# Layer 1 input projections and biases regrouped so that, after the opening half-body, each PSUM bank is filled within one half-body

A Trainium2 kernel in raw Bass, reviewed for correctness before it was run.

## The reference

~~~python
import numpy as np
import jax
import jax.numpy as jnp
def _softmax(x, axis=-1):
    return jax.nn.softmax(x, axis=axis)
def _gelu(x):
    return jax.nn.gelu(x, approximate=True)
def _silu(x):
    return jax.nn.silu(x)
def _sigmoid(x):
    return jax.nn.sigmoid(x)
def _layernorm(x, axis=-1, eps=1e-05):
    m = jnp.mean(x, axis=axis, keepdims=True)
    v = jnp.var(x, axis=axis, keepdims=True)
    return (x - m) / jnp.sqrt(v + eps)
def _scatter_add(tgt, idx, src, axis=0):
    return tgt.at[idx].add(src)
def _segment_sum(src, seg, n):
    return jax.ops.segment_sum(src, seg, n)
kernel_name = 'mk_cond_resid_d2_seqx_r8_c2f0b0'
def setup_inputs(seed: int=0):
    np.random.seed(seed)
    _w = jnp.asarray
    def _rec_inputs():
        import jax
        import jax.numpy as jnp
        _rk = jax.random.key(seed)
        x = -0.000125 + 0.9999 * jax.random.normal(jax.random.fold_in(_rk, 1), (32, 128, 128), jnp.float32)
        _lenS = 128 - jax.random.randint(jax.random.fold_in(_rk, 7), (32,), 0, max(1, 128 // 4) + 1, jnp.int32)
        _lenS2 = 128 - jax.random.randint(jax.random.fold_in(_rk, 8), (32,), 0, max(1, 128 // 4) + 1, jnp.int32)
        cond_1024 = -0.00493535 + 1.00056 * jax.random.normal(jax.random.fold_in(_rk, 11), (32, 128), jnp.float32)
        return (x, cond_1024)
    x, cond_1024 = _rec_inputs()
    def _L0_cond_setup():
        import jax, jax.numpy as jnp
        import numpy as np
        import math
        N, T, D, H = (64, 64, 128, 128)
        key = jax.random.key(seed)
        k1, k2, k3, k4 = jax.random.split(key, 4)
        x = jax.random.normal(k1, (N, T, D), dtype=jnp.float32)
        h0 = jax.random.normal(k2, (N, H), dtype=jnp.float32)
        Wx = jax.random.normal(k3, (D, 4 * H), dtype=jnp.float32) / math.sqrt(D)
        Wh = jax.random.normal(k4, (H, 4 * H), dtype=jnp.float32) / math.sqrt(H)
        b = jnp.zeros((4 * H,), dtype=jnp.float32)
        return {'x': x, 'h0': h0, 'Wx': Wx, 'Wh': Wh, 'b': b}
    _L0_cond_all = _L0_cond_setup()
    _L0_cond_in = {k: v for k, v in _L0_cond_all.items() if k in ('Wx', 'Wh', 'b')}
    del _L0_cond_all
    def _L1_cond_setup():
        import jax, jax.numpy as jnp
        from jax import lax
        import numpy as np
        B, T, U = (64, 64, 128)
        key = jax.random.key(seed)
        k1, k2, k3 = jax.random.split(key, 3)
        x = jax.random.normal(k1, (B, T, U), dtype=jnp.float32)
        h0 = jax.random.normal(k2, (B, U), dtype=jnp.float32)
        limit = float(np.sqrt(6.0 / (2 * U + 2 * U)))
        weight = jax.random.uniform(k3, (2 * U, 2 * U), minval=-limit, maxval=limit, dtype=jnp.float32)
        bias = jnp.zeros((2 * U,), dtype=jnp.float32)
        return {'x': x, 'h0': h0, 'weight': weight, 'bias': bias}
    _L1_cond_all = _L1_cond_setup()
    _L1_cond_in = {k: v for k, v in _L1_cond_all.items() if k in ('weight', 'bias')}
    del _L1_cond_all
    return {'x': x, 'cond_1024': cond_1024, 'L0_cond_Wx': _L0_cond_in['Wx'], 'L0_cond_Wh': _L0_cond_in['Wh'], 'L0_cond_b': _L0_cond_in['b'], 'L1_cond_weight': _L1_cond_in['weight'], 'L1_cond_bias': _L1_cond_in['bias']}
def reference(x, cond_1024, L0_cond_Wx, L0_cond_Wh, L0_cond_b, L1_cond_weight, L1_cond_bias):
    import jax
    import jax.numpy as jnp
    def _L0_cond_ref(x, h0, Wx, Wh, b):
        import jax, jax.numpy as jnp
        import numpy as np
        import math
        N, T, D, H = (64, 64, 128, 128)
        Hdim = h0.shape[1]
        xW = jnp.einsum('ntd,dg->ntg', x, Wx) + b
        def step(carry, xw_t):
            prev_h, prev_c = carry
            a = xw_t + prev_h @ Wh
            i = jax.nn.sigmoid(a[:, :Hdim])
            f = jax.nn.sigmoid(a[:, Hdim:2 * Hdim])
            o = jax.nn.sigmoid(a[:, 2 * Hdim:3 * Hdim])
            g = jnp.tanh(a[:, 3 * Hdim:])
            next_c = f * prev_c + i * g
            next_h = o * jnp.tanh(next_c)
            return ((next_h, next_c), next_h)
        c0 = jnp.zeros_like(h0)
        _, hs = jax.lax.scan(step, (h0, c0), jnp.swapaxes(xW, 0, 1))
        return jnp.swapaxes(hs, 0, 1)
    def _L1_cond_ref(x, h0, weight, bias):
        import jax, jax.numpy as jnp
        from jax import lax
        import numpy as np
        B, T, U = (64, 64, 128)
        units = h0.shape[-1]
        def step(h, xt):
            cell_inputs = jnp.concatenate([xt, h], axis=-1)
            m = cell_inputs @ weight + bias
            g_act = m[:, :units]
            c_act = m[:, units:]
            c = jnp.tanh(c_act)
            g = jax.nn.sigmoid(g_act + 1.0)
            h_new = g * h + (1.0 - g) * c
            return (h_new, h_new)
        xs = jnp.swapaxes(x, 0, 1)
        _, ys = lax.scan(step, h0, xs)
        return jnp.swapaxes(ys, 0, 1)
    x = x + _L0_cond_ref(x, cond_1024, L0_cond_Wx, L0_cond_Wh, L0_cond_b)
    x = x + _L1_cond_ref(x, cond_1024, L1_cond_weight, L1_cond_bias)
    return x
_drawn_inputs = setup_inputs
def setup_inputs(seed=0):
    import zlib
    import numpy as np
    out = dict(_drawn_inputs(seed))
    spreads = {'L0_cond_b': (0.0, 0.1), 'L1_cond_bias': (0.0, 0.1)}
    factors = {}
    for name, (base, spread) in spreads.items():
        noise = np.random.default_rng([zlib.crc32(name.encode()), seed]).standard_normal(out[name].shape)
        drawn = base * np.exp(spread * noise) if base else spread * noise
        out[name] = jnp.asarray(drawn.astype(out[name].dtype))
    for name, factor in factors.items():
        out[name] = (out[name] * factor).astype(out[name].dtype)
    return out
~~~

## The kernel before

This version passed the check below.

~~~python
import concourse.bass as bass
from concourse import mybir
from contextlib import ExitStack
F32 = mybir.dt.float32
F16 = mybir.dt.float16
BF16 = mybir.dt.bfloat16
ALU = mybir.AluOpType
ACT = mybir.ActivationFunctionType
P = 128
N = 32
T = 128
GS = 8
HS = 4
HALVES = T // HS
BODY = 16
SLOTS = BODY // HS
CHUNKS = SLOTS + 2
RING = 8
PARTS = 4
QUADRANT = 32
ONE_ROW = 3 * QUADRANT
GATE_F, GATE_I, GATE_G, GATE_O = range(4)
NG = 4
BEGIN = (1, 3, 5, 7)
EARLY_GATES = (GATE_G, GATE_O, GATE_I)
LIFT = 64.0
FP16_MAX = 65504.0
WARM = 13
def two_layer_recurrence(nc, xt, early_in, wh, w_forget, b, w1, out_t):
    xt_h = xt.rearrange("d (g c) -> g d c", g=HALVES)
    out_h = out_t.rearrange("d (g c) -> g d c", g=HALVES)
    ctx = ExitStack()
    with ctx:
        def sb(name, shape, dt=F32):
            return ctx.enter_context(nc.sbuf_tensor(name, shape, dt))
        def bank(name):
            return ctx.enter_context(nc.psum_tensor(name, [P, 512], F32))
        def sem(name):
            return ctx.enter_context(nc.semaphore(name))
        early = sb("early", [P, N + 3 * P + CHUNKS * HS * N])
        condT, xT = early[:, 3 * P:3 * P + N], early[:, 3 * P + N:]
        wx_s = {q: early[:, at * P:(at + 1) * P] for at, q in enumerate(EARLY_GATES)}
        w_f = sb("w_f", [P, 2 * P])
        wh_raw = sb("wh_raw", [P, 3 * P])
        wh_rest = sb("wh_rest", [P, 3 * P])
        wh_third = sb("wh_third", [P, 3 * P], BF16)
        wh_scaled = sb("wh_scaled", [P, 3 * P])
        wh_fp16 = sb("wh_fp16", [P, 3 * P], F16)
        w1_raw = sb("w1_raw", [P, 2, 2 * P])
        w1x_gate = sb("w1x_gate", [P, P])
        w1x_scaled = sb("w1x_scaled", [P, 2 * P])
        w1x_rest = sb("w1x_rest", [P, 2 * P])
        w1x_third = sb("w1x_third", [P, 2 * P], BF16)
        w1x_fp16 = sb("w1x_fp16", [P, 2 * P], F16)
        w1h_scaled = sb("w1h_scaled", [P, 2 * P])
        bias_rows = sb("bias_rows", [NG + 2, P])
        bias_rest = sb("bias_rest", [NG + 2, P])
        bias_lhs = sb("bias_lhs", [P, P], BF16)
        pick_sum = sb("pick_sum", [P, NG + 2])
        pick = sb("pick", [P, NG + 2], BF16)
        ident = sb("ident", [P, P])
        blank = sb("blank", [P, SLOTS])
        cond_half = sb("cond_half", [P, N])
        hT = sb("hT", [P, RING, N])
        h_high = sb("h_high", [P, PARTS, N], F16)
        h_low = sb("h_low", [P, PARTS, N], F16)
        scan_add = sb("scan_add", [P, N, 2])
        cell_kept = sb("cell_kept", [P, N])
        out_gate = sb("out_gate", [P, N])
        acts1 = sb("acts1", [P, 3, RING, N])
        pair1 = sb("pair1", [P, 2, N])
        x1T = sb("x1T", [P, RING, N])
        outT = sb("outT", [P, SLOTS, HS * N])
        last = sb("last", [P, 4, N])
        gate_banks = [bank(f"gate_{name}") for name in "figo"]
        cell_bank, act_bank = bank("cell_bank"), bank("act_bank")
        cell = cell_bank[:, 0:2 * N].rearrange("p (n two) -> p n two", two=2)
        tanh_c = act_bank[:, 0:N]
        spare = GS * N
        forget = gate_banks[GATE_F][:, spare:spare + N]
        scan_mul = act_bank[:, N:3 * N].rearrange("p (n two) -> p n two", two=2)
        a1 = [bank(f"a1_{i}") for i in range(2)]
        last_candidate = gate_banks[GATE_G][:, 0:N]
        x_in = [sem(f"x_in{i}") for i in range(CHUNKS)]
        ahead_used = sem("ahead_used")
        w_f_in, wh_in, w1x_in, w1h_in = sem("w_f_in"), sem("wh_in"), sem("w1x_in"), sem("w1h_in")
        b_in = sem("b_in")
        out_free = [sem(f"out_free{i}") for i in range(SLOTS)]
        ident_zero, ident_ready = sem("ident_zero"), sem("ident_ready")
        pick_step, pick_ready, bias_ready = sem("pick_step"), sem("pick_ready"), sem("bias_ready")
        zeros_ready = sem("zeros_ready")
        wh_split, wh_scaled_ready, fp16_ready = sem("wh_split"), sem("wh_scaled_ready"), sem("fp16_ready")
        half_ready = sem("half_ready")
        w1_gate_ready, w1_scaled, w1_split = [sem(f"w1_{n}") for n in ("gate_ready", "scaled", "split")]
        f_summed, i_summed, g_summed, o_summed = [sem(f"{n}_summed") for n in "figo"]
        o_ready = sem("o_ready")
        f_ready, tanh_c_ready, cell_ready = sem("f_ready"), sem("tanh_c_ready"), sem("cell_ready")
        scan_in_ready = sem("scan_in_ready")
        high_ready, h_ready, low_ready = sem("high_ready"), sem("h_ready"), sem("low_ready")
        a1_summed, acts1_ready = sem("a1_summed"), sem("acts1_ready")
        pair1_ready = sem("pair1_ready")
        u_ready = sem("u_ready")
        x1_ready, out_ready = sem("x1_ready"), sem("out_ready")
        last_step, last_half = sem("last_step"), sem("last_half")
        block = ctx.enter_context(nc.Block())
        def upper(ap):
            return ap.bitcast(BF16).rearrange("p (n two) -> p n two", two=2)[:, :, 1]
        def parts_of(scaled, rest, third, q):
            columns = slice(q * P, (q + 1) * P)
            return upper(scaled[:, columns]), upper(rest[:, columns]), third[:, columns]
        def u_of(j):
            return acts1[:, 1, j % RING, :]
        def gate_step(q, j):
            k = (j - BEGIN[q]) % GS
            return gate_banks[q][:, k * N:(k + 1) * N]
        def a1_step(j):
            o = (j + HS) % GS * 2 * N
            return a1[(j + HS) // GS % 2][:, o:o + 2 * N]
        def schedule(body):
            for s0 in range(0, T, BODY):
                body(s0, s0 == 0, s0 == T - BODY)
        @block.gpsimd
        def _(pool):
            nc.gpsimd.memset(ident[:, :], 0.0).then_inc(ident_zero, 1)
            pool.wait_ge(ident_zero, 1)
            nc.gpsimd.affine_select(out=ident[:, :], in_=ident[:, :], compare_op=ALU.not_equal, fill=1.0,
                                    base=0, pattern=[[-1, P]], channel_multiplier=1).then_inc(ident_ready, 1)
            pool.wait_ge(x_in[0], 16)
            nc.gpsimd.tensor_scalar(cond_half[:, :], condT[:, :], 0.5, None, ALU.mult).then_inc(half_ready, 1)
            nc.gpsimd.tensor_scalar(u_of(RING - 1), condT[:, :], 2.0, None, ALU.mult).then_inc(u_ready, 1)
            pool.wait_ge(wh_split, 4)
            for q in range(2):
                columns = slice(q * P, (q + 1) * P)
                pool.wait_ge(w1_scaled, q + 1)
                nc.gpsimd.tensor_tensor(w1x_rest[:, columns], w1x_scaled[:, columns], upper(w1x_scaled[:, columns]),
                                        ALU.subtract).then_inc(w1_split, 1)
            pool.wait_ge(w1_split, 2)
            pool.wait_ge(fp16_ready, 2)
            nc.gpsimd.tensor_tensor(w1x_third[:, :], w1x_rest[:, :], upper(w1x_rest[:, :]),
                                    ALU.subtract).then_inc(w1_split, 1)
        @block.sync
        def _(sp):
            def load_x(h, chunk):
                sp.dma_start(xT[:, chunk * HS * N:(chunk + 1) * HS * N], xt_h[h]).then_inc(x_in[chunk], 16)
            def store(h, slot):
                sp.wait_ge(out_ready, h + 1)
                sp.dma_start(out_h[h], outT[:, slot, :]).then_inc(out_free[slot], 16)
            sp.dma_start(early[:, 0:3 * P + N + HS * N], early_in).then_inc(x_in[0], 16)
            load_x(1, 1)
            sp.dma_start(w1_raw[:, 0, :], w1[:, 0:2 * P]).then_inc(w1x_in, 16)
            sp.dma_start(w_f[:, :], w_forget).then_inc(w_f_in, 16)
            sp.dma_start(w1_raw[:, 1, :], w1[:, 2 * P:4 * P]).then_inc(w1h_in, 16)
            load_x(2, 2)
            load_x(3, 3)
            for ahead in range(2):
                load_x(SLOTS + ahead, SLOTS + ahead)
            def body(b, load, load_ahead, last=False):
                for c in range(SLOTS):
                    h = SLOTS * b + c
                    if load_ahead and c == SLOTS - 1:
                        sp.wait_ge(ahead_used, b + 1)
                        for ahead in range(2):
                            load_x(SLOTS * (b + 2) + ahead, SLOTS + ahead)
                    if load:
                        sp.wait_ge(x1_ready, h + 1)
                        load_x(h + SLOTS, c)
                    if last and c == SLOTS - 1:
                        o = (HS - 1) * N
                        sp.wait_ge(out_ready, HALVES)
                        sp.dma_start(out_h[h][:, 0:o], outT[:, c, 0:o]).then_inc(last_half, 16)
                        sp.wait_ge(out_ready, HALVES + 1)
                        sp.dma_start(out_h[h][:, o:], outT[:, c, o:]).then_inc(out_free[c], 16)
                    else:
                        store(h, c)
            body(0, True, True)
            with sp.Fori(1, T // BODY - 2) as b_reg:
                body(b_reg, True, True)
            body(T // BODY - 2, True, False)
            body(T // BODY - 1, False, False, True)
            for slot in range(SLOTS):
                sp.wait_ge(out_free[slot], 16 * (1 + HALVES // SLOTS))
            sp.wait_ge(last_half, 16)
        @block.tensor
        def _(pe):
            def project0(q, first, steps, begins=True):
                k = (first - BEGIN[q]) % GS
                weights = w_f[:, 0:P] if q == GATE_F else wx_s[q]
                return nc.tensor.matmul(gate_banks[q][:, k * N:(k + steps) * N], weights,
                                        xT[:, first * N:(first + steps) * N], start=begins, stop=False,
                                        skip_group_check=True)
            def bias0(q, first, steps=GS, begins=False):
                k = (first - BEGIN[q]) % GS
                nc.tensor.matmul(gate_banks[q][:, k * N:(k + steps) * N], bias_lhs[:, :],
                                 pick[:, q:q + 1].to_broadcast([P, steps * N]),
                                 start=begins, stop=False, skip_group_check=True)
            def half1(first):
                o = (first + HS) % GS * 2 * N
                return a1[(first + HS) // GS % 2][:, o:o + HS * 2 * N].rearrange("p (t g n) -> p t g n", t=HS, g=2)
            def project1(q, first, begins=False):
                weights = w1x_gate[:, :] if q == 0 else w1_raw[:, 0, P:2 * P]
                nc.tensor.matmul(half1(first)[:, :, q, :], weights,
                                 xT[:, first * N:(first + HS) * N].rearrange("p (t n) -> p t n", t=HS),
                                 start=begins, stop=False, skip_group_check=True)
            def bias1(first, begins=False):
                nc.tensor.matmul(half1(first), bias_lhs[:, :],
                                 pick[:, NG:NG + 2].unsqueeze(1).unsqueeze(3).to_broadcast([P, HS, 2, N]),
                                 start=begins, stop=False, skip_group_check=True)
            def first_state(q, done):
                nc.tensor.matmul(gate_step(q, 0), wh_raw[:, (q - 1) * P:q * P], condT,
                                 start=False, stop=True, skip_group_check=True).then_inc(done, 1)
            def forget_sum(j):
                nc.tensor.matmul(gate_step(GATE_F, j), w_f[:, P:2 * P],
                                 hT[:, (j - 1) % RING, :], start=False, stop=True,
                                 skip_group_check=True).then_inc(f_summed, 1)
            def high(q, j):
                for weights in parts_of(wh_scaled, wh_rest, wh_third, q - 1):
                    nc.tensor.matmul(gate_step(q, j), weights, h_high[:, (j - 1) % PARTS, :],
                                     start=False, stop=False, skip_group_check=True)
            def low(q, j, done):
                nc.tensor.matmul(gate_step(q, j), wh_fp16[:, (q - 1) * P:q * P], h_low[:, (j - 1) % PARTS, :],
                                 start=False, stop=True, skip_group_check=True).then_inc(done, 1)
            def layer1_input(j):
                for q in range(2):
                    to = a1_step(j)[:, q * N:(q + 1) * N]
                    for weights in parts_of(w1x_scaled, w1x_rest, w1x_third, q):
                        nc.tensor.matmul(to, weights, h_high[:, j % PARTS, :],
                                         start=False, stop=False, skip_group_check=True)
                    mm = nc.tensor.matmul(to, w1x_fp16[:, q * P:(q + 1) * P], h_low[:, j % PARTS, :],
                                          start=False, stop=False, skip_group_check=True)
                return mm
            def layer1_first():
                pe.wait_ge(half_ready, 1)
                pe.wait_ge(w1h_in, 16)
                for q, state in ((0, cond_half[:, :]), (1, condT)):
                    nc.tensor.matmul(a1_step(0)[:, q * N:(q + 1) * N], w1_raw[:, 1, q * P:(q + 1) * P],
                                     state, start=q == 0, stop=False, skip_group_check=True)
            def input_whole(j, gate, candidate):
                for to, weights in ((candidate, w1_raw[:, 0, P:2 * P]), (gate, w1x_gate[:, :])):
                    mm = nc.tensor.matmul(to, weights, hT[:, j % RING, :], start=False, stop=False,
                                          skip_group_check=True)
                return mm
            def layer1_whole(r, j):
                if r == 1:
                    pe.wait_ge(w1_scaled, 3)
                pe.wait_ge(u_ready, r + 1)
                for q in range(2):
                    mm = nc.tensor.matmul(a1_step(j)[:, q * N:(q + 1) * N], w1h_scaled[:, q * P:(q + 1) * P],
                                          u_of(j - 1), start=False, stop=True, skip_group_check=True)
                mm.then_inc(a1_summed, 1)
            def layer1_last(j):
                pe.wait_ge(scan_in_ready, 2 * T - 1)
                nc.tensor.matmul(last_candidate, w1_raw[:, 0, P:2 * P], xT[:, j * N:(j + 1) * N],
                                 start=True, stop=False, skip_group_check=True)
                nc.tensor.matmul(last_candidate, bias_lhs[:, :], pick[:, NG + 1:NG + 2].to_broadcast([P, N]),
                                 start=False, stop=False, skip_group_check=True)
                pe.wait_ge(acts1_ready, T - 1)
                pe.wait_ge(h_ready, T)
                sums = ((1, last_candidate), (0, a1_step(j)[:, 0:N]))
                input_whole(j, sums[1][1], last_candidate)
                pe.wait_ge(u_ready, T)
                for q, to in sums:
                    nc.tensor.matmul(to, w1h_scaled[:, q * P:(q + 1) * P], u_of(j - 1),
                                     start=False, stop=True, skip_group_check=True).then_inc(a1_summed, 1)
            ones = nc.const_aps.tensor(1.0, [P, 1], BF16)
            def warm(times, to=a1[1][:, 0:2 * P], begins=True):
                for _ in range(times):
                    nc.tensor.matmul(to, ones.to_broadcast([P, P]),
                                     ones.to_broadcast([P, 2 * P]), start=begins, stop=True,
                                     skip_group_check=True)
            warm(WARM)
            pe.wait_ge(x_in[0], 16)
            project0(GATE_I, 0, 3)
            project0(GATE_O, 0, HS)
            pe.wait_ge(x_in[1], 16)
            project0(GATE_G, 0, 5)
            pe.wait_ge(pick_ready, 1)
            pe.wait_ge(bias_ready, 1)
            bias0(GATE_G, 0, 5)
            bias0(GATE_I, 0, 3)
            pe.wait_ge(wh_in, 16)
            first_state(GATE_G, g_summed)
            first_state(GATE_I, i_summed)
            bias0(GATE_O, 0, 7)
            first_state(GATE_O, o_summed)
            pe.wait_ge(w_f_in, 16)
            def body(s0, first, last):
                for j in range(BODY):
                    s, m, k = s0 + j, j // GS, j % GS
                    r, l = s - 1, (j - 1) % BODY
                    opens, ends, next1 = first and m == 0, last and m == 1, (m + 1) * GS
                    if not (first and j == 0):
                        pe.wait_ge(h_ready, s)
                        forget_sum(j)
                        if first and j == 1:
                            pe.wait_ge(wh_split, 3)
                        pe.wait_ge(high_ready, s)
                        high(GATE_G, j)
                        if first and j == 1:
                            pe.wait_ge(fp16_ready, 1)
                        pe.wait_ge(low_ready, s)
                        low(GATE_G, j, g_summed)
                        high(GATE_I, j)
                        low(GATE_I, j, i_summed)
                        if first and j == 1:
                            pe.wait_ge(wh_split, 4)
                        high(GATE_O, j)
                        low(GATE_O, j, o_summed)
                        if first and j == 1:
                            pe.wait_ge(w1x_in, 16)
                            project1(1, 0)
                            pe.wait_ge(w1_gate_ready, 1)
                            project1(0, 0)
                            bias1(0)
                            pe.wait_ge(w1_split, 3)
                            pe.wait_ge(fp16_ready, 2)
                            layer1_input(l).then_inc(a1_summed, 1)
                        else:
                            pe.wait_ge(acts1_ready, s - 1)
                            layer1_input(l)
                            if k == 6 and opens:
                                project1(0, next1)
                            elif k == 6 and not ends:
                                bias1(next1 + HS)
                            if k == 7 and opens:
                                project1(1, next1)
                            elif k == 7 and not ends:
                                project1(1, next1 + HS)
                            if first and k == 0 and m == 1:
                                bias1(GS)
                            layer1_whole(r, l)
                    a, b = j + 1, j + HS
                    a_steps, b_steps = (max(min(HS, BODY - t), 0) if ends else HS for t in (a, b))
                    if k == 0:
                        if m == 0:
                            pe.wait_ge(x_in[0], s0 + 16)
                            pe.wait_ge(x_in[1], s0 + 16)
                        if not (first and j == 0):
                            pe.wait_ge(scan_in_ready, 2 * s + 1)
                        project0(GATE_F, a, a_steps)
                    if k == 1 and not opens:
                        if not ends:
                            pe.wait_ge(x_in[2 if m == 0 else 4], s0 + 16)
                        pe.wait_ge(scan_in_ready, 2 * s + 1)
                        project0(GATE_F, b, b_steps, False)
                    if k == 2:
                        pe.wait_ge(scan_in_ready, 2 * s + 1)
                        project0(GATE_I, a, a_steps)
                    if k == 3:
                        if not ends:
                            pe.wait_ge(x_in[3 if m == 0 else 5], s0 + 16)
                        if not opens:
                            pe.wait_ge(scan_in_ready, 2 * s + 1)
                            project0(GATE_I, b, b_steps, False)
                    if k == 4:
                        pe.wait_ge(scan_in_ready, 2 * s + 1)
                        project0(GATE_G, a, a_steps)
                    if k == 5 and opens:
                        pe.wait_ge(scan_in_ready, 2 * s + 1)
                        project0(GATE_I, b - 2, HS, False)
                    elif k == 5 and not ends:
                        pe.wait_ge(scan_in_ready, 2 * s + 1)
                        project0(GATE_G, b, b_steps, False)
                    bias_steps = BODY - a if ends else GS
                    if k == 6:
                        pe.wait_ge(o_ready, s + 1)
                        bias0(GATE_O, a, bias_steps, True)
                    if k == 6:
                        project0(GATE_O, a, a_steps, False)
                    if k == 7 and not ends:
                        pe.wait_ge(o_ready, s + 1)
                        mm = project0(GATE_O, b, b_steps, False)
                        if m == 1:
                            mm.then_inc(ahead_used, 1)
                    if k in (0, 2, 4):
                        bias0((GATE_F, GATE_I, GATE_G)[k // 2], a, bias_steps)
                    if opens:
                        if k == 0:
                            layer1_first()
                        if k == 2:
                            pe.wait_ge(x_in[2], 16)
                            project0(GATE_F, b - 1, HS, False)
                        if k == 3:
                            pe.wait_ge(o_ready, s + 1)
                            project0(GATE_O, HS, 3, False)
                        if k in (3, 4):
                            project1(k - 3, HS, k == 3)
                        if k == 4:
                            bias1(HS)
                        if k == 5:
                            project0(GATE_G, b, b_steps, False)
                    elif first and k in (0, 2):
                        project1(k // 2, GS + HS, k == 0)
                    elif k == 2 and not ends:
                        bias1(next1)
                    elif first and k == 4:
                        bias1(GS + HS)
                        bias1(next1)
                    elif k in (1, 3, 5) and not ends:
                        project1(int(k == 3), next1 + k // 5 * HS, k == 5)
                    if ends and k in (1, 3):
                        warm(2, a1[0][:, 2 * P:4 * P], False)
                    if ends and k > 4:
                        warm({5: 3, 6: 1, 7: 4}[k])
            schedule(body)
            layer1_last(BODY - 1)
        @block.scalar
        def _(act):
            act.dma_start(bias_rows[:, :], b).then_inc(b_in, 16)
            act.dma_start(wh_raw[:, :], wh).then_inc(wh_in, 16)
            act.wait_ge(zeros_ready, 1)
            nc.scalar.activation(blank[:, 0:1], blank[:, 0:1], ACT.Sigmoid)
            act.wait_ge(wh_in, 16)
            for columns in (slice(0, 2 * P), slice(2 * P, 3 * P)):
                nc.scalar.activation(wh_scaled[:, columns], wh_raw[:, columns], ACT.Copy,
                                     scale=1.0 / LIFT).then_inc(wh_scaled_ready, 1)
            def scale_input(q):
                return nc.scalar.activation(w1x_scaled[:, q * P:(q + 1) * P], w1_raw[:, 0, q * P:(q + 1) * P],
                                            ACT.Copy, scale=0.5 * (q + 1) / LIFT)
            def scale_state(q):
                return nc.scalar.activation(w1h_scaled[:, q * P:(q + 1) * P], w1_raw[:, 1, q * P:(q + 1) * P],
                                            ACT.Copy, scale=0.25 * (q + 1))
            def gate(out, q, j, func):
                return nc.scalar.activation(out, gate_step(q, j), func)
            def gates(s, j, first):
                if not first:
                    act.wait_ge(f_summed, s)
                    gate(forget, GATE_F, j, ACT.Sigmoid).then_inc(f_ready, 1)
                act.wait_ge(g_summed, s + 1)
                gate(scan_add[:, :, 0], GATE_G, j, ACT.Tanh)
                act.wait_ge(i_summed, s + 1)
                gate(scan_mul[:, :, 1], GATE_I, j, ACT.Sigmoid).then_inc(scan_in_ready, 1)
                if first:
                    act.wait_ge(w1x_in, 16)
                    scale_input(0).then_inc(w1_scaled, 1)
                act.wait_ge(o_summed, s + 1)
                gate(out_gate[:, :], GATE_O, j, ACT.Sigmoid).then_inc(o_ready, 1)
                if first:
                    scale_input(1).then_inc(w1_scaled, 1)
            def state(s):
                act.wait_ge(cell_ready, s + 1)
                nc.scalar.activation(tanh_c[:, :], cell[:, :, 1], ACT.Tanh).then_inc(tanh_c_ready, 1)
                if s < T - 1:
                    nc.scalar.activation(cell_kept[:, :], cell[:, :, 1], ACT.Copy)
            def layer1(r, j):
                i = (j - 1) % RING
                act.wait_ge(a1_summed, r + 1)
                nc.scalar.activation(acts1[:, 0:3:2, i, :], a1_step(j).rearrange("p (g n) -> p g n", g=2),
                                     ACT.Tanh).then_inc(acts1_ready, 1)
            def body(s0, first, last):
                for j in range(BODY):
                    s = s0 + j
                    gates(s, j, first and j == 0)
                    state(s)
                    if first and j == 0:
                        nc.scalar.activation(w1x_gate[:, :], w1_raw[:, 0, 0:P], ACT.Copy,
                                             scale=0.5).then_inc(w1_gate_ready, 1)
                        act.wait_ge(w1h_in, 16)
                        scale_state(0)
                        scale_state(1).then_inc(w1_scaled, 1)
                    if not (first and j == 0):
                        layer1(s - 1, (j - 1) % BODY)
            def layer1_last(j):
                i = (j - 1) % RING
                act.wait_ge(a1_summed, T)
                nc.scalar.activation(acts1[:, 2, i, :], last_candidate, ACT.Tanh).then_inc(acts1_ready, 1)
                act.wait_ge(a1_summed, T + 1)
                nc.scalar.activation(acts1[:, 0, i, :], a1_step(j)[:, 0:N], ACT.Tanh).then_inc(acts1_ready, 1)
            schedule(body)
            layer1_last(BODY - 1)
        @block.vector
        def _(dve):
            steps = [0]
            def then(ins):
                steps[0] += 1
                ins.then_inc(pick_step, 1)
                dve.wait_ge(pick_step, steps[0])
            for slot in range(SLOTS):
                nc.vector.memset(blank[:, slot:slot + 1], 0.0).then_inc(out_free[slot], 16)
            nc.vector.memset(scan_mul.rearrange("p n two -> p (n two)"), 0.0)
            nc.vector.memset(scan_add[:, :, :].rearrange("p n two -> p (n two)"), 0.0).then_inc(zeros_ready, 1)
            then(nc.vector.memset(bias_lhs[:, :], 0.0))
            nc.vector.memset(bias_lhs[ONE_ROW:P, :], 1.0)
            dve.wait_ge(ident_ready, 1)
            then(nc.vector.tensor_tensor(pick_sum[:, :], ident[:, 0:NG + 2], ident[:, QUADRANT:QUADRANT + NG + 2],
                                         ALU.add))
            then(nc.vector.tensor_tensor(pick_sum[:, :], pick_sum[:, :],
                                         ident[:, 2 * QUADRANT:2 * QUADRANT + NG + 2], ALU.add))
            then(nc.vector.tensor_tensor(pick_sum[:, NG:NG + 1], pick_sum[:, NG:NG + 1],
                                         ident[:, ONE_ROW:ONE_ROW + 1], ALU.add))
            nc.vector.tensor_copy(pick[:, 0:NG], pick_sum[:, 0:NG])
            nc.vector.tensor_scalar(pick[:, NG:NG + 1], pick_sum[:, NG:NG + 1], 0.5, None, ALU.mult)
            nc.vector.tensor_copy(pick[:, NG + 1:NG + 2], pick_sum[:, NG + 1:NG + 2]).then_inc(pick_ready, 1)
            dve.wait_ge(b_in, 16)
            then(nc.vector.tensor_tensor(bias_rest[:, :], bias_rows[:, :], upper(bias_rows[:, :]), ALU.subtract))
            nc.vector.tensor_tensor(bias_lhs[0:NG + 2, :], bias_rest[:, :], upper(bias_rest[:, :]), ALU.subtract)
            nc.vector.tensor_copy(bias_lhs[QUADRANT:QUADRANT + NG + 2, :], upper(bias_rest[:, :]))
            nc.vector.tensor_copy(bias_lhs[2 * QUADRANT:2 * QUADRANT + NG + 2, :],
                                  upper(bias_rows[:, :])).then_inc(bias_ready, 1)
            split = (slice(0, 2 * P), slice(2 * P, 3 * P))
            for turn, columns in enumerate(split):
                dve.wait_ge(wh_scaled_ready, turn + 1)
                nc.vector.tensor_tensor(wh_rest[:, columns], wh_scaled[:, columns], upper(wh_scaled[:, columns]),
                                        ALU.subtract).then_inc(wh_split, 1)
            for turn, columns in enumerate(split):
                dve.wait_ge(wh_split, turn + 1)
                nc.vector.tensor_tensor(wh_third[:, columns], wh_rest[:, columns], upper(wh_rest[:, columns]),
                                        ALU.subtract).then_inc(wh_split, 1)
            def to_fp16(out, scaled):
                nc.vector.tensor_scalar(out, scaled, FP16_MAX, -FP16_MAX, ALU.min, ALU.max).then_inc(fp16_ready, 1)
            def keep(s):
                dve.wait_ge(f_ready, s)
                nc.vector.tensor_tensor(scan_add[:, :, 1], forget, cell_kept[:, :],
                                        ALU.mult).then_inc(scan_in_ready, 1)
            def scan(s):
                dve.wait_ge(scan_in_ready, 2 * s + 1)
                nc.vector.tensor_tensor_scan(cell[:, :, :].rearrange("p n two -> p (n two)"),
                                             scan_mul.rearrange("p n two -> p (n two)"),
                                             scan_add[:, :, :].rearrange("p n two -> p (n two)"),
                                             0.0, ALU.mult, ALU.add).then_inc(cell_ready, 1)
            def hidden(s, j):
                dve.wait_ge(tanh_c_ready, s + 1)
                nc.vector.tensor_tensor(hT[:, j % RING, :], out_gate[:, :], tanh_c[:, :], ALU.mult).then_inc(h_ready, 1)
                if s == T - 1:
                    return
                nc.vector.scalar_tensor_tensor(out=h_high[:, j % PARTS, :], in0=out_gate[:, :], scalar=LIFT,
                                               in1=tanh_c[:, :], op0=ALU.mult, op1=ALU.mult).then_inc(high_ready, 1)
            def hidden_low(s, j):
                dve.wait_ge(high_ready, s + 1)
                nc.vector.scalar_tensor_tensor(out=h_low[:, j % PARTS, :], in0=hT[:, j % RING, :], scalar=LIFT,
                                               in1=h_high[:, j % PARTS, :], op0=ALU.mult,
                                               op1=ALU.subtract).then_inc(low_ready, 1)
            def layer1_pair(r, j):
                i = (j - 1) % RING
                dve.wait_ge(acts1_ready, r + 1)
                nc.vector.scalar_tensor_tensor(out=pair1[:, 0, :], in0=acts1[:, 0, i, :], scalar=1.0,
                                               in1=acts1[:, 1, i, :], op0=ALU.add, op1=ALU.mult)
                nc.vector.scalar_tensor_tensor(out=pair1[:, 1, :], in0=acts1[:, 0, i, :], scalar=1.0,
                                               in1=acts1[:, 2, i, :], op0=ALU.subtract,
                                               op1=ALU.mult).then_inc(pair1_ready, 1)
            def layer1_state(r, j):
                dve.wait_ge(pair1_ready, r + 1)
                nc.vector.scalar_tensor_tensor(out=u_of(j), in0=pair1[:, 0, :], scalar=0.5,
                                               in1=pair1[:, 1, :], op0=ALU.mult,
                                               op1=ALU.subtract).then_inc(u_ready, 1)
            def add_layer0(s, j, x_count):
                i, slot = j % RING, j // HS
                dve.wait_ge(h_ready, s + HS)
                dve.wait_ge(x_in[slot], x_count)
                nc.vector.tensor_tensor(x1T[:, i:i + HS, :].rearrange("p t n -> p (t n)"),
                                        hT[:, i:i + HS, :].rearrange("p t n -> p (t n)"),
                                        xT[:, j * N:(j + HS) * N], ALU.add).then_inc(x1_ready, 1)
            def add_layer1(j, steps, free):
                i, slot, o = j % RING, j // HS, j % HS * N
                if o == 0:
                    dve.wait_ge(out_free[slot], free)
                done = nc.vector.scalar_tensor_tensor(
                    out=outT[:, slot, o:o + steps * N],
                    in0=acts1[:, 1, i:i + steps, :].rearrange("p t n -> p (t n)"), scalar=0.5,
                    in1=x1T[:, i:i + steps, :].rearrange("p t n -> p (t n)"), op0=ALU.mult, op1=ALU.add)
                if steps == HS:
                    done.then_inc(out_ready, 1)
                return done
            def last_result(j):
                i = (j - 1) % RING
                z, u, c = [acts1[:, a, i, :] for a in range(3)]
                x1_u, x1_u_c, toward, step = [last[:, a, :] for a in range(4)]
                dve.wait_ge(x1_ready, HALVES)
                nc.vector.scalar_tensor_tensor(out=x1_u, in0=u, scalar=0.25, in1=x1T[:, j % RING, :],
                                               op0=ALU.mult, op1=ALU.add).then_inc(last_step, 1)
                add_layer1(BODY - HS, HS - 1, T).then_inc(out_ready, 1)
                dve.wait_ge(acts1_ready, T)
                dve.wait_ge(last_step, 1)
                nc.vector.scalar_tensor_tensor(out=toward, in0=u, scalar=0.5, in1=c,
                                               op0=ALU.mult, op1=ALU.subtract).then_inc(last_step, 1)
                nc.vector.scalar_tensor_tensor(out=x1_u_c, in0=c, scalar=0.5, in1=x1_u,
                                               op0=ALU.mult, op1=ALU.add).then_inc(last_step, 1)
                dve.wait_ge(acts1_ready, T + 1)
                dve.wait_ge(last_step, 2)
                nc.vector.scalar_tensor_tensor(out=step, in0=z, scalar=0.5, in1=toward,
                                               op0=ALU.mult, op1=ALU.mult).then_inc(last_step, 1)
                dve.wait_ge(last_step, 4)
                nc.vector.tensor_tensor(outT[:, SLOTS - 1, (HS - 1) * N:], x1_u_c, step,
                                        ALU.add).then_inc(out_ready, 1)
            def body(s0, first):
                for j in range(BODY):
                    s = s0 + j
                    l0, l1 = [(j - back) % BODY for back in (1, 2)]
                    layer1_runs = not (first and j < 2)
                    if not (first and j == 0):
                        hidden(s - 1, l0)
                        hidden_low(s - 1, l0)
                    if first and j == 1:
                        dve.wait_ge(w1_scaled, 2)
                        to_fp16(w1x_fp16[:, :], w1x_scaled[:, :])
                    if layer1_runs:
                        layer1_pair(s - 2, l1)
                        layer1_state(s - 2, l1)
                    if not (first and j == 0):
                        keep(s)
                    scan(s)
                    if first and j == 0:
                        to_fp16(wh_fp16[:, :], wh_scaled[:, :])
                    if j % HS == 0 and s:
                        add_layer0(s - HS, (j - HS) % BODY, s0 + 16 if j else s0)
                    if j % HS == 2 and s > HS:
                        dve.wait_ge(u_ready, s)
                        add_layer1((j - HS - 2) % BODY, HS, s0 + 16 if j > HS else s0)
            for s0 in range(0, T, BODY):
                body(s0, s0 == 0)
            hidden(T - 1, BODY - 1)
            layer1_pair(T - 2, BODY - 2)
            layer1_state(T - 2, BODY - 2)
            add_layer0(T - HS, BODY - HS, T)
            last_result(BODY - 1)
_INS = ["x", "early", "L0_cond_Wh", "forget", "biases", "L1_cond_weight"]
def kernel(**inputs):
    import numpy as _np
    import concourse.bacc as _bacc
    from concourse import mybir as _mybir
    from concourse.bass_utils import run_bass_kernel_spmd as _run
    nc = _bacc.Bacc("TRN2", target_bir_lowering=False, num_devices=1)
    x = _np.asarray(inputs["x"])
    n, t, d = x.shape
    def _by_gate(w):
        w = _np.asarray(w)
        return _np.concatenate([w[:, q * d:(q + 1) * d] for q in (1, 0, 3, 2)], axis=1)
    xt = x.transpose(2, 1, 0).reshape(d, t * n)
    wx, wh = _by_gate(inputs["L0_cond_Wx"]), _by_gate(inputs["L0_cond_Wh"])
    laid = {
        "x": xt,
        "early": _np.concatenate([wx[:, q * d:(q + 1) * d] for q in EARLY_GATES]
                                 + [_np.asarray(inputs["cond_1024"]).T, xt[:, :HS * n]], axis=1),
        "L0_cond_Wh": wh[:, d:],
        "forget": _np.concatenate([wx[:, :d], wh[:, :d]], axis=1),
        "biases": _np.concatenate([_by_gate(_np.asarray(inputs["L0_cond_b"]).reshape(1, -1)).reshape(NG, d),
                                   _np.asarray(inputs["L1_cond_bias"]).reshape(2, d)]),
        "L1_cond_weight": _np.asarray(inputs["L1_cond_weight"]).reshape(2, d, 2 * d).transpose(1, 0, 2).reshape(d, 4 * d),
    }
    arrays, args = {}, []
    for name in _INS:
        a = _np.ascontiguousarray(laid[name])
        arrays[f"in_{name}_dram"] = a
        args.append(nc.dram_tensor(f"in_{name}_dram", a.shape, _mybir.dt.from_np(a.dtype), kind="ExternalInput").ap())
    out = nc.dram_tensor("out_0_dram", (d, t * n), F32, kind="ExternalOutput").ap()
    two_layer_recurrence(nc, *args, out)
    r = _run(nc, [arrays], core_ids=[0])
    return _np.ascontiguousarray(r.results[0]["out_0_dram"].reshape(d, t, n).transpose(2, 1, 0))
~~~

## The change

The change simplifies how the tensor engine adds layer 1's `x` projection and bias to the `a1` banks between the recurrent matmuls. Each half-body now opens one `a1` bank with four steps at k = 1, 2, 3, then adds the next four steps to the same bank at k = 5, 6, 7. Every half-body after the first follows one schedule. This removes special cases of the first body's second half and four warm-up matmuls in the last one.

~~~diff
--- before.py
+++ after.py
@@ -319,13 +319,11 @@
                             layer1_input(l)
                             if k == 6 and opens:
                                 project1(0, next1)
                             elif k == 6 and not ends:
-                                bias1(next1 + HS)
-                            if k == 7 and opens:
+                                bias1(next1)
+                            if k == 7 and not ends:
                                 project1(1, next1)
-                            elif k == 7 and not ends:
-                                project1(1, next1 + HS)
                             if first and k == 0 and m == 1:
                                 bias1(GS)
                             layer1_whole(r, l)
                     a, b = j + 1, j + HS
@@ -387,19 +385,14 @@
                         if k == 4:
                             bias1(HS)
                         if k == 5:
                             project0(GATE_G, b, b_steps, False)
-                    elif first and k in (0, 2):
-                        project1(k // 2, GS + HS, k == 0)
-                    elif k == 2 and not ends:
-                        bias1(next1)
-                    elif first and k == 4:
-                        bias1(GS + HS)
-                        bias1(next1)
-                    elif k in (1, 3, 5) and not ends:
-                        project1(int(k == 3), next1 + k // 5 * HS, k == 5)
-                    if ends and k in (1, 3):
-                        warm(2, a1[0][:, 2 * P:4 * P], False)
+                    elif k in (1, 3):
+                        project1(k // 3, m * GS + HS, k == 1)
+                    elif k == 2:
+                        bias1(m * GS + HS)
+                    elif k == 5 and not ends:
+                        project1(0, next1)
                     if ends and k > 4:
                         warm({5: 3, 6: 1, 7: 4}[k])
             schedule(body)
             layer1_last(BODY - 1)
~~~

## The check

The check is the build for the chip, then a run in the instruction-level simulator with its race detector on. The run must end, and the outputs must be finite and agree with the reference within bounds. The ways it can end:

A. it passes
B. a data race: two accesses to the same memory (SBUF, PSUM or DRAM) that nothing orders, a PSUM bank conflict among them
C. a semaphore race: a wait that different increments can meet, or an increment or clear that is not ordered with a wait and can change what the wait sees
D. deadlock or hang: instructions wait on each other for ever, whether the build finds the cycle, the simulator stops, or the run times out
E. NaN or inf turns up in an output or on the way
F. wrong values: finite, but they differ from the reference by more than the check allows
G. a read of memory that was never written or still holds another tile's data, or an access out of bounds
H. the build refuses the kernel: no space, an operand or instruction that the hardware rules do not allow, or a check of the builder such as low-precision accumulation
I. the chip stops the program with an error

## The review, before the run

**Map of the banks.** `a1_step(j)` puts steps 12–15 and the next body's 0–3 in `a1[0]`, and steps 4–11 in `a1[1]`. Each bank is one full 2 KiB bank, and every matmul here writes all four quadrants.

**Coverage, safe.**
- Opening half: steps 0–3, 4–7 and 8–11 are filled as before, with `bias1(GS)` at j = 8.
- Other halves: `m*GS+HS` at k = 1, 2, 3, then `next1` at k = 5, 6, 7.
- Every step gets two projections and one bias, all before its `layer1_input` (step 4 at j = 5, step 8 at j = 9, step 12 at j = 13, step 16 at the next j = 1).
- The last half still projects steps 12–15, because k = 1, 2, 3 have no `not ends` test.

**Accumulate bits, safe.** `project1(0, ..., True)` clears `a1[1]` at j = 1 and `a1[0]` at j = 9. `pe.wait_ge(acts1_ready, s - 1)` shows steps up to s-2 consumed. The last earlier users are step 11 of the previous body and step 3, so no open sum loses its bits. The second four steps then find clear bits and overwrite.

**x chunks, safe.**
- Chunk 1 is covered by `x_in[1]` at k = 0, chunk 2 by `x_in[2]` at k = 1, and chunk 3 by `x_in[3]` at k = 3 of m = 0.
- Chunk 4 is covered by `x_in[4]` at k = 1 of m = 1.
- Reloading chunks 1–3 waits on `x1_ready`, which follows later hidden states and so later PE work.
- Chunk 4's last layer 1 read, `project1(1, 16)`, precedes the matmul that increments `ahead_used`.

**Semaphores, safe.** No increment or wait count changed.

**Warm matmuls, safe.** At j = 13–15 of the last body they write `a1[1]`. Steps up to 11 are consumed, and ACT is reading `a1[0]`.

**PE writes against ACT reads of one bank: least trust.** In iteration s, `layer1_whole(r, l)` raises `a1_summed` to s. ACT may then read `a1_step` of step s-1. PE learns that this read has ended only at the next iteration's `acts1_ready` wait. Any PE write placed below `layer1_whole` must therefore go to the other bank.

- k = 1, 2, 3, m = 0: writes `a1[1]` while ACT reads steps 0–2 in `a1[0]`. Safe.
- k = 1, 2, 3, m = 1: writes `a1[0]` while ACT reads steps 8–10 in `a1[1]`. Safe.
- k = 6, 7: same bank as the sums in use, but issued after the `acts1_ready` wait and before `layer1_whole`. Safe.
- k = 5: `elif k == 5 and not ends: project1(0, next1)` sits below `layer1_whole`. At j = 5 it writes steps 8–11 in `a1[1]` while ACT's pending read is step 4, also in `a1[1]`. At j = 13 it writes steps 16–19 in `a1[0]` while ACT reads step 12 in `a1[0]`.

The first occurrence is j = 13 of the first body. PE writes columns 256–511 (gate halves) and ACT reads columns 0–63.

The only wait between is `pe.wait_ge(scan_in_ready, 2 * s + 1)`. ACT raises that in `gates(s)`, and its program order is `gates(s)`, `state(s)`, `layer1(s - 1)`. The wait thus proves only that `layer1(s - 2)` ended. Nothing orders the PE write with the ACT read.

Disjoint columns do not help: the Trainium skill's PSUM page says two engines on the same bank and quadrant collide whatever the address. The old k = 5 call targeted `next1 + HS`, which is the other bank. The gate banks follow the same discipline, with every projection and bias write after step 0 behind `scan_in_ready` or `o_ready`.

The likely timing puts the PE write before ACT gets there, so the values would probably be right. A detector that looks only at overlap in time could miss it.

**Numerics and build.** Operand shapes and dtypes are unchanged. Only the accumulation order differs.

Chances: A 0.18, B 0.75, C 0.01, D 0.01, E 0.01, F 0.02, G 0.01, H 0.005, I 0.005.

Forecast: B

## The result

The version failed with a data race.

~~~text
PsumBankConflict: PSUM bank conflict (core 0): Activation READ(a1_0) and the earlier PE WRITE(a1_0) both use PSUM bank 6, partitions 0-31, and nothing orders them: the earlier instruction is PE instruction #356 and engine Activation is only synchronized with PE instructions through #354. Two engines may not access one 2048-byte PSUM bank within the same 32-partition quadrant at the same time, reads included and whether or not their bytes overlap (here partitions 0-127 on PE and 0-127 on Activation): the bank is one single-ported RAM per partition and the hardware does not arbitrate. On trn2 the NEFF runs to completion and NRT reports TRAINIUM_NC_ERROR_TYPE_PSUM_COLLISION (NRT_EXEC_COMPLETED_WITH_ERR, code 1004), a colliding read can return corrupted data and a colliding Activation or DVE write is mostly dropped; measured for every pairing of a PE write, an Activation read or write and a DVE read or write in one block, clean across quadrants and across banks. Order the two with a semaphore wait, or put them on different banks. (neuron-cc's scheduler fences such pairs, in a pass concourse does not run; Tile serializes the accesses to each PSUM bank.)
Prior Instruction I-673 :  PE Matmult out=[dt.float32@a1_0_set+256:[[512, 128], [64, 4], [1, 32]]] in=[dt.float32@early_set+928:[[1184, 128], [1, 128]], dt.float32@w1x_gate_set:[[128, 128], [1, 128]]] start_tensor_calc=False stop_tensor_calc=False tile_size=(128, 128) tile_position=(0, 0) 
Current Instruction I-4481 : ACT Activation wait:S[a1_summed]>=13 out=[dt.float32@acts1_set+96:[[768, 128], [512, 2], [1, 32]]] in=[dt.float32@a1_0_set:[[512, 128], [1, 64]], 0, 1, 0] func=ActivationFunctionType.Tanh  update:S[acts1_ready]++1
~~~

## The repair

A later version passed the same check. Against the failing version:

~~~diff
--- before.py
+++ after.py
@@ -317,7 +317,7 @@
                         else:
                             pe.wait_ge(acts1_ready, s - 1)
                             layer1_input(l)
-                            if k == 6 and opens:
+                            if k == (6 if opens else 5) and not ends:
                                 project1(0, next1)
                             elif k == 6 and not ends:
                                 bias1(next1)
@@ -390,8 +390,6 @@
                         project1(k // 3, m * GS + HS, k == 1)
                     elif k == 2:
                         bias1(m * GS + HS)
-                    elif k == 5 and not ends:
-                        project1(0, next1)
                     if ends and k > 4:
                         warm({5: 3, 6: 1, 7: 4}[k])
             schedule(body)
~~~

## Which parts matter

Each of these was run through the same check:

- only the part of the repair at lines 320 to 320 (from `if k == 6 and opens:`) of the failing version: failed with a data race, as before
- only the part of the repair at lines 393 to 394 (from `elif k == 5 and not ends:`) of the failing version: gave wrong values ("output 0 (32, 128, 128): relative error 7.714e-02 (under 2e-2 is asked for); farthest at (5, 34, 51): 0.581688404083252 for -0.1848587989807129")

## Why

**The fault.** The change put this call below `layer1_whole(r, l)`, at k = 5:

`elif k == 5 and not ends:`
`project1(0, next1)`

In the first body it is first reached at j = 13, since j = 5 takes the `if opens:` branch. There m = 1 and `next1` is 16. `half1(16)` takes bank (16 + 4) // 8 % 2 = 0 at column (20 % 8) · 64 = 256. The tool's prior instruction has that address, `a1_0_set+256`, with `w1x_gate_set` as weights. Its `early_set+928` is 416 columns of weights and state plus 16 · 32, so it is step 16.

**Events at s = 13, in PE order.**
- `pe.wait_ge(acts1_ready, s - 1)` shows that ACT has finished layer 1 through step 11.
- `layer1_input(12)` and `layer1_whole(12, 12)` finish the sum of step 12, and the last matmul raises `a1_summed` to 13.
- `pe.wait_ge(scan_in_ready, 2 * s + 1)` waits for 27.
- `project0(GATE_G, ...)` is issued, then `project1(0, 16)` writes `a1[0]`.

ACT's `layer1(12, 12)` waits for `a1_summed` at 13, as the message prints, and reads step 12. That is bank (12 + 4) // 8 % 2 = 0, columns 0–63.

So ACT is ordered only after the matmul that raised `a1_summed`. This fits the message: #354 would be that matmul, #355 the `project0` and #356 the write. The instruction numbers were not counted from the start of the program.

In the other direction, the `scan_in_ready` count of 27 needs ACT's 14 increments through `gates(13)` and DVE's 13. ACT runs `gates(s)`, `state(s)`, `layer1(s - 1)` in that order, so 27 proves only that `layer1(11)` ended. Neither side waits for the other.

By the same count, later bodies repeat the pattern at j = 5 (steps 8–11 against step 4, both in `a1[1]`). They also repeat it at j = 13, except in the last body. The run stopped before showing these.

The old k = 5 call was `project1(int(k == 3), next1 + k // 5 * HS, k == 5)`. At j = 13 it wrote step 20 onward, in `a1[1]`, while ACT read `a1[0]`.

**The repair.** It is one move in two pieces.
- Line 320 issues the projection at k = 5 before `layer1_whole`, and keeps k = 6 for the opening half.
- Lines 393–394 delete the late call.

The write now follows the `acts1_ready` wait, which ends ACT's reads through step s − 2. It also precedes, in PE order, the matmul whose `a1_summed` increment releases the read of step s − 1. That gives a real order on both sides, so the fault is cured and not merely hidden.

**The runs of parts.**
- Line 320 alone still raced, because the late call remained. It would also add the projection twice, but no values were shown.
- Deleting lines 393–394 alone ended with wrong values and no race report, so that call carried the conflict the checker saw. Without it, the gate's `x` projection is missing for the first four steps of each half-body from the third on (steps 16–19, 24–27 and so on). The worst output is at t = 34, inside the unprojected steps 32–35.

Both pieces are needed.

**Not settled.** The failing version's values were never compared. Whether the two accesses overlap in time was not shown either.

## On a chip

It could do harm on a chip: the PSUM page says that a TensorE write and a ScalarE read of one bank and quadrant at the same time raise `PSUM_COLLISION` (status 1004), and the colliding read mostly returns wrong data, disjoint columns included. By the code, `scan(s)` waits for the same `scan_in_ready` count as the PE write, and ACT still has the wait for `cell_ready` and `state(s)` before its own read. An overlap therefore looks unlikely unless PE is late with its own earlier matmuls, but nothing forbids it. No chip run is shown.

## The review in hindsight

The review was right, in both the letter and the place. The deciding step was to split each iteration at `layer1_whole` and require every `a1` write below it to go to the bank ACT is not reading: "Any PE write placed below `layer1_whole` must therefore go to the other bank."

Testing each k against that rule isolated k = 5. The numbers it gave match the tool's message: j = 13 of the first body, PE writing the gate halves of columns 256–511, ACT reading columns 0–63 of step 12 in `a1[0]`. It also checked the one wait in between and found that `scan_in_ready` at `2 * s + 1` covers only `layer1(s - 2)`.

Its remark that the values would probably be right was not settled, since the run stopped at the conflict. Its remark that a detector looking only at overlap in time could miss the fault did not matter here: the message reports missing order between the engines.

## What to carry to other kernels

When PSUM work is rescheduled among banks, list for each write the bank it targets and the bank the reading engine may hold at that point in program order; disjoint columns of one bank and quadrant do not make the pair safe. For every wait in front of such a write, count which earlier instruction of the reader it proves finished, because a wait can be one trip short. When a contribution to a sum is moved, check the new place and the removal of the old together: here one piece alone still raced and the other alone gave wrong values.
